# A change to a kernel

A Trainium2 kernel in raw Bass. Each change is traced through the code before it is run; then its result is given, and at the end why.

## The inputs

From the reference program:

~~~python
kernel_name = 'mk_perceiver_d1_seqx_r4_3e5853'
~~~

The reference program's inputs, by name, type and shape:

~~~text
x: float32 [16, 64, 256]
ctx_1024: float32 [16, 256, 256]
mask_BxS2_bk0: bool [16, 256]
L0_xattn_Wq: float32 [256, 256]
L0_xattn_Wkv: float32 [256, 512]
L0_xattn_Wproj: float32 [256, 256]
L0_xattn_bproj: float32 [256]
L0_attn_norm_w: float32 [256]
L0_attn_norm_b: float32 [256]
L0_attn_in_proj_w: float32 [1024, 256]
L0_attn_conv_w: float32 [512, 1, 4]
L0_attn_conv_b: float32 [512]
L0_attn_x_proj_w: float32 [33, 512]
L0_attn_dt_w: float32 [512, 1]
L0_attn_dt_b: float32 [512]
L0_attn_A_log: float32 [512, 16]
L0_attn_D_skip: float32 [512]
L0_attn_out_proj_w: float32 [256, 512]
L0_ffn_w_gate: float32 [1024, 256]
L0_ffn_w_up: float32 [1024, 256]
L0_ffn_w_down: float32 [256, 1024]
~~~

## The kernel

This version passes the check below. Parts that the changes do not touch are left out, as marked.

~~~python
from contextlib import ExitStack
import concourse.bass as bass
from concourse import mybir
ALU = mybir.AluOpType
ACT = mybir.ActivationFunctionType
AX = mybir.AxisListType.X
F32 = mybir.dt.float32
BF16 = mybir.dt.bfloat16
U8 = mybir.dt.uint8
P = 128
B, L, D = 16, 64, 256
LK = 256
H, HD = 16, 16
KD = D // P
NT = B * L // P
TK = 2 * LK
UNITS = 8
DI, DS, DC = 512, 16, 4
NC = DI // P
TG = 512
NG = B * L // TG
SG = TG // L
FI = 1024
NFI = FI // P
# ... lines 25 to 28 left out
VEC_CONVW, VEC_CONVB, VEC_DTW, VEC_DTB, VEC_D, VEC_ALOG, VEC_NW, VEC_NB = 0, 16, 20, 24, 28, 32, 96, 98
NVEC = 100
CON_ID, CON_PAR, CON_M64 = 0, 128, 130
NROWS = DS + 1
NCON = CON_M64 + L
B_ROW = 96
NH, GT = 2, TG // P
HN = DS // NH
HU = 2 * HN * L
NHU = NG * NC * NH * GT
NSLOT = NG * NC * NH
RING_H, RING_X = 4, 5
LAG_ACC = 3
PE, ACTE, DVE, POOL, SP = "tensor", "scalar", "vector", "pool", "sync"
LAG_TURN, LAG_VALUES = 1, 3
LAG_INVERT, LAG_COPY_ODD, LAG_COPY_EVEN = 1, 3, 3
PE_KEYS0, PE_KEYS1, PE_QUERIES_IN, PE_QUERIES, PE_VALS0 = 0, 2, 2, 3, 4
PE_VALS1, PE_PROJECT, PE_SCAN_IN = 5, 3, 6
# ... lines 47 to 51 left out
class Tile:
    def __init__(self, i, c):
        self.i, self.c, self.par = i, c, c % 2
        self.t = i * 2 + c
        self.half = i + c // 2
    def step(self, n):
        return Tile(self.i, self.c + n)
def build(nc, x, ctx_t, mask, wq, wkv, wproj, bproj, vecs, cons, win, wall, wout, wg, wu, wd, out):
    with ExitStack() as ctx:
        def sb(name, shape, dt=F32):
            return ctx.enter_context(nc.sbuf_tensor(name, shape, dt))
        from_one = {e: [] for e in (PE, ACTE, DVE, POOL, SP)}
        def sem(name, by=None):
            s = ctx.enter_context(nc.semaphore(name))
            if by is not None:
                from_one[by].append(s)
            return s
        con = sb("con", [P, NCON])
        vec = sb("vec", [P, NVEC])
        ident = con[:, CON_ID:CON_ID + P]
# ... lines 72 to 75 left out
        xnt = sb("xnt", [P, KD, NT * P])
# ... lines 77 to 90 left out
        a_neg = sb("a_neg", [P, NC, DS])
        zst = sb("zst", [P, NG, GT, DI])
        xc = sb("xc", [P, RING_X, TG])
        delta = sb("delta", [P, RING_X, TG])
        u_sb = sb("u_sb", [P, 2, TG])
        ones = u_sb[:, 0, 0:P]
        yz = sb("yz", [P, 2, TG])
        bsb = yz[:, 1]
        o_even = yz[:, 0, 0:D].rearrange("p (g q) -> p g q", g=4)
        att = yz[:, 0, D:2 * D].rearrange("p (g q) -> p g q", g=4)
        dtb = sb("dtb", [P, TG])
        bounce = nc.dram_tensor("bounce", (NG, NROWS, TG), F32).ap()
        bt = sb("bt", [P, GT, NH, HN])
        wgq = sb("wgq", [P, KD, FI], BF16)
        wuq = sb("wuq", [P, KD, FI], BF16)
        wdq = sb("wdq", [P, NFI, D], BF16)
        wsum = sb("wsum", [P, 3])
        wmean = sb("wmean", [P, 3])
        winv = sb("winv", [P, 3])
        both = sb("both", [P, 26624])
        def first_use(at, n):
            return both[:, at:at + n]
        q2 = first_use(0, 1024).rearrange("p (a k b r q) -> p a k b r q", a=2, k=KD, b=2, r=2)
        sm = first_use(3072, 4096).rearrange("p (a n) -> p a n", a=UNITS)
        kt_sb = first_use(7168, 2048).rearrange("p (a k n) -> p a k n", a=2, k=KD)
        v_sb = first_use(9216, 2048).rearrange("p (a b k d) -> p a b k d", a=2, b=2, k=2)
# ... lines 117 to 124 left out
        xn1t = first_use(25344, 256).rearrange("p (k t) -> p k t", k=KD)
        wproj_sb = first_use(25600, 512).rearrange("p (k n) -> p k n", k=KD)
        bproj_sb = first_use(26112, 256)
        da = [both[:, 4096 * k:4096 * (k + 1)] for k in range(2)]
# ... lines 129 to 135 stand in the diff
        f_hqtb = [dtb[:, P * (2 + k):P * (3 + k)].bitcast(BF16).rearrange("p (k t) -> p k t", k=KD)
                  for k in range(2)]
        f_s = [sb(f"f_s{t}", [P, 16]) for t in range(NT)]
        f_sg = [xc[:, 2 * k:2 * k + 2].rearrange("p a t -> p (a t)") for k in range(2)]
        f_gu = [zst[:, 0, 2 * k:2 * k + 2].rearrange("p a t -> p (a t)") for k in range(2)]
        f_gi = [delta[:, 2 * k:2 * k + 2].rearrange("p a t -> p (a t)") for k in range(2)]
        f_gqb = [bd[:, 0, k].bitcast(BF16) for k in range(2)]
        f_gqtb = [bd[:, 1, k].bitcast(BF16).rearrange("p (k t) -> p k t", k=NFI) for k in range(2)]
# ... lines 144 to 149 left out
        ps = ctx.enter_context(nc.psum_tensor("ps", [P, 8 * 512], F32))
        def bank(k, n=1):
            return ps[:, 512 * k:512 * (k + n)]
# ... lines 153 to 162 left out
        ln_stats = [sem(f"ln_stats{n}", DVE) for n in range(3)]
        ln_mv = [sem(f"ln_mv{n}", DVE) for n in range(3)]
        ln_ve = [sem(f"ln_ve{n}", POOL) for n in range(3)]
        ln_rstd = [sem(f"ln_rstd{n}", POOL) for n in range(3)]
        ln_out = [sem(f"ln_out{n}", DVE) for n in range(3)]
        xb_ready = sem("xb_ready", POOL)
        x1t_ready, x1t_sb = sem("x1t_ready", PE), sem("x1t_sb", ACTE)
        q_ready, q2_ready = sem("q_ready", PE), sem("q2_ready", DVE)
        k_ready = [sem("k_ready0", PE), sem("k_ready1", PE)]
        k_sb = [sem("k_sb0", ACTE), sem("k_sb1", DVE)]
        v_ready = [sem("v_ready0", PE), sem("v_ready1", PE)]
        v_in_sb = [sem("v_in_sb0", ACTE), sem("v_in_sb1", DVE)]
        maskf_ready = sem("maskf_ready", DVE)
        s_ready = sem("s_ready", PE)
        masked = sem("masked", DVE)
        expd = sem("expd", ACTE)
        rden_ready = sem("rden_ready", DVE)
        normed = sem("normed", POOL)
        pt_ready = sem("pt_ready", PE)
        pt_in_sb = [sem("pt_in_sb0", ACTE), sem("pt_in_sb1", DVE)]
        pv_done = sem("pv_done", PE)
        o_even_ready, att_ready = sem("o_even_ready", DVE), sem("att_ready", DVE)
        proj_ready, y1_ready = sem("proj_ready", PE), sem("y1_ready", DVE)
        resid_ready = sem("resid_ready", POOL)
        x3t_ready, xnt_ready = sem("x3t_ready", PE), sem("xnt_ready", ACTE)
        w_abs, w_sum, w_mean = sem("w_abs", ACTE), sem("w_sum"), sem("w_mean")
        w_inv, w_step = sem("w_inv"), sem("w_step")
        a_exp, a_ready = sem("a_exp"), sem("a_ready")
        inproj_ready, z_sb = sem("inproj_ready", PE), sem("z_sb", ACTE)
        conv_step, xc_ready = sem("conv_step", DVE), sem("xc_ready", ACTE)
        z_silu = sem("z_silu", ACTE)
# ... lines 194 to 203 stand in the diff
        outproj_ready, x2_ready = sem("outproj_ready", PE), sem("x2_ready", DVE)
        f_st, f_ve, f_rs = sem("f_st", DVE), sem("f_ve", POOL), sem("f_rs", POOL)
        f_xn, f_max, f_cl = sem("f_xn", POOL), sem("f_max", DVE), sem("f_cl", DVE)
        f_inv, f_sgs = sem("f_inv", DVE), sem("f_sgs", DVE)
        f_hi_ready, f_hq = sem("f_hi_ready", POOL), sem("f_hq", POOL)
        f_hqt, f_hqt_sb = sem("f_hqt", PE), sem("f_hqt_sb", ACTE)
        f_gate, f_up, f_silu = sem("f_gate", PE), sem("f_up", PE), sem("f_silu", ACTE)
        f_min2, f_max2 = sem("f_min2", DVE), sem("f_max2", DVE)
        f_gu_ready, f_cl2, f_inv2 = sem("f_gu_ready", DVE), sem("f_cl2", DVE), sem("f_inv2", DVE)
        f_a, f_os, f_gi_ready = sem("f_a", DVE), sem("f_os", DVE), sem("f_gi_ready", ACTE)
        f_gq, f_gqt, f_gqt_sb = sem("f_gq", DVE), sem("f_gqt", PE), sem("f_gqt_sb", ACTE)
        f_down, f_out = sem("f_down", PE), sem("f_out", DVE)
# ... lines 216 to 218 left out
        def count(n):
            return (max(n, 0) if isinstance(n, int) else n) + 1
# ... lines 221 to 223 left out
        def lagged(tile, u, lag, first, fn, only=None):
# ... lines 225 to 250 left out
        def _(sp):
# ... lines 252 to 274 left out
            for g in range(NG):
# ... lines 276 to 285 left out
                for nh in range(NH):
                    for tt in range(GT):
# ... lines 288 to 290 left out
                        rows = bounce[g, nh * HN:(nh + 1) * HN, tt * P:(tt + 1) * P]
# ... lines 292 to 302 left out
        def _(pe):
            start(pe, PE)
            def scores(tile, u):
# ... lines 306 to 311 left out
                for bb in range(2):
                    for v in (u, u + 1):
                        rows = slice(32 * (v % 4), 32 * (v % 4) + 32)
                        mm = pe.matmul(bank(v % 2)[:, bb * LK:(bb + 1) * LK],
# ... lines 316 to 327 left out
            def values(tile, u):
# ... lines 329 to 335 left out
                for bb in range(2):
                    for kt in range(2):
                        for j in range(4):
                            mm = pe.matmul(o_ps[32 * j:32 * j + 32, (hf * 2 + bb) * P:(hf * 2 + bb + 1) * P],
# ... lines 340 to 342 left out
            def keys(tile, hf):
# ... lines 344 to 348 left out
                for k in range(KD):
                    mm = pe.matmul(bank(6 - hf), wkv_sb[:, k, hf * P:(hf + 1) * P], ctx_sb[:, tile.par, k],
# ... lines 351 to 358 left out
            def queries(tile):
                pe.wait_ge(x1t_sb, count(tile.t + 1))
                pe.wait_ge(k_sb[0], count(tile.t + 1))
                for hf in range(KD):
                    for k in range(KD):
                        mm = pe.matmul(bank(6)[:, hf * P:(hf + 1) * P], wq_sb[:, k, hf * P:(hf + 1) * P],
                                       xn1t[:, k], start=k == 0, stop=k == KD - 1)
                mm.then_inc(q_ready, 1)
            def vals(tile, bb):
# ... lines 368 to 371 left out
                for kt in range(2):
                    for k in range(KD):
                        mm = pe.matmul(bank(5 + bb)[:, kt * D:(kt + 1) * D],
# ... lines 375 to 377 left out
            def project(tile, more):
# ... lines 379 to 381 left out
                for hf in range(KD):
                    mm = pe.matmul(bank(7)[:, 0:D], att[:, 2 * hf:2 * hf + 2].rearrange("p b q -> p (b q)"),
                                   wproj_sb[:, hf], start=hf == 0, stop=hf == KD - 1)
                mm.then_inc(proj_ready, 1)
            def scan_in(tile, b=7):
                pe.wait_ge(ln_out[2], count(tile.t + 1))
                for k in range(KD):
                    tr = pe.transpose(bank(b)[:, k * P:(k + 1) * P], xn3[:, k * P:(k + 1) * P], ident)
                tr.then_inc(x3t_ready, 1)
            def in_proj(g, m, k, free):
                if m == 0:
                    pe.wait_ge(loaded2, N_LOADED2)
                    pe.wait_ge(xnt_ready, count((g + 1) * GT * 2))
                pe.wait_ge(free[0], count(free[1]))
                for j in range(KD):
                    if m < NC:
                        mm = pe.matmul(bank(k), win_sb[:, j, m * P:(m + 1) * P], xnt[:, j, g * TG:(g + 1) * TG],
                                       start=j == 0, stop=j == KD - 1)
                    else:
                        at = (g * GT + m - NC) * P
                        mm = pe.matmul(bank(k), xnt[:, j, at:at + P], win_sb[:, j, DI:2 * DI],
                                       start=j == 0, stop=j == KD - 1)
                mm.then_inc(inproj_ready, 1)
# ... lines 405 to 458 left out
            t7 = Tile(0, NT - 1)
            for u in range(UNITS, UNITS + LAG_TURN):
                lagged(t7, u, LAG_TURN, False, turn_probs)
            for u in range(UNITS, UNITS + LAG_VALUES):
                lagged(t7, u, LAG_VALUES, False, values, (3, 7))
            def x_proj(g, c, k, free):
                pe.wait_ge(free[0], count(free[1]))
                pe.wait_ge(xc_ready, count(g * NC + c + 1))
                mm = pe.matmul(bank(k), wall_sb[:, c], xc[:, ring_x(g, c)], start=c == 0, stop=c == NC - 1)
                if c == NC - 1:
                    mm.then_inc(pr_ready, 1)
# ... lines 470 to 490 stand in the diff
                    pe.wait_ge(att_ready, count(NT))
                elif i == 1:
                    pe.wait_ge(bsb_ready, count(1))
                else:
                    pe.wait_ge(yz_ready, count(i - 1))
                pe.wait_ge(consts, N_LATE_CONSTS)
                pe.wait_ge(xc_ready, count(i + 1))
                for tt in range(GT):
                    mm = pe.matmul(bank(4 + i % 2)[:, tt * P:(tt + 1) * P],
                                   xc[:, i % RING_X, tt * P:(tt + 1) * P], diagd[:, i % NC],
                                   start=tt == 0, stop=False, skip_group_check=True)
                mm.then_inc(y_seed, 1)
            def inflow(hu):
                e = Half(hu)
                if hu < 2:
                    pe.wait_ge(masked, count(NT * 16))
                    pe.wait_ge(pt_in_sb[0], count(NT * 4))
# ... lines 508 to 522 stand in the diff
                e = Half(hu)
                pe.wait_ge(g_ready, count(hu + 1))
                for n in range(HN):
                    mm = pe.matmul(bank(4 + e.idx % 2)[:, e.tt * P:(e.tt + 1) * P], h_sb[:, hu % RING_H, n * P:(n + 1) * P], ident, start=False,
                                   stop=e.nh == NH - 1 and n == HN - 1, is_transpose=True, skip_group_check=True)
                mm.then_inc(y_acc, 1)
            def turn_gated(g, tt, k, free):
                pe.wait_ge(free[0], count(free[1]))
                pe.wait_ge(yz_ready, count(g * NC + NC))
                for c in range(NC):
                    tr = pe.transpose(bank(k)[:, c * P:(c + 1) * P], zst[:, g, tt, c * P:(c + 1) * P], ident)
                tr.then_inc(yzt_ready, 1)
            def out_proj(g, half, k, free):
                pe.wait_ge(free[0], count(free[1]))
                for tt in (2 * half, 2 * half + 1):
                    pe.wait_ge(yz_sb, count(g * GT + tt + 1))
                    for c in range(NC):
                        mm = pe.matmul(bank(k)[:, tt % 2 * D:(tt % 2 + 1) * D], yz[:, tt % 2, c * P:(c + 1) * P],
                                       wout_sb[:, c], start=c == 0, stop=c == NC - 1)
                    mm.then_inc(outproj_ready, 1)
            def out_proj_of(g, tt, k):
                pe.wait_ge(x2_ready, count(g * GT + tt // 2 * 2))
                pe.wait_ge(yz_sb, count(g * GT + tt + 1))
                for c in range(NC):
                    mm = pe.matmul(bank(k)[:, tt % 2 * D:(tt % 2 + 1) * D], yz[:, tt % 2, c * P:(c + 1) * P],
                                   wout_sb[:, c], start=c == 0, stop=c == NC - 1)
                mm.then_inc(outproj_ready, 1)
# ... lines 550 to 556 stand in the diff
                    pe.wait_ge(yz_ready, count(NG * NC - 1))
                for j in range(KD):
                    tr = pe.transpose(f_turn(k)[:, j * P:(j + 1) * P], f_hqb[t % 2][:, j * P:(j + 1) * P], identb[:])
                tr.then_inc(f_hqt, 1)
            def gates(t):
                pe.wait_ge(f_hqt_sb, count(max(t + 1, 2)))
                pe.wait_ge(f_silu, count(t))
                for n in range(2):
                    for j in range(KD):
                        mm = pe.matmul(bank(6 + n), f_hqtb[t % 2][:, j], wgq[:, j, n * 512:(n + 1) * 512],
                                       start=j == 0, stop=j == KD - 1)
                mm.then_inc(f_gate, 1)
            def up(t):
# ... lines 570 to 572 left out
                for n in range(2):
                    for j in range(KD):
                        mm = pe.matmul(bank(n), f_hqtb[t % 2][:, j], wuq[:, j, n * 512:(n + 1) * 512],
                                       start=j == 0, stop=j == KD - 1)
                mm.then_inc(f_up, 1)
            def activations(t):
                if t == 0:
                    pe.wait_ge(yz_ready, count(NG * NC))
# ... lines 581 to 586 left out
            def down(t):
                pe.wait_ge(f_gqt_sb, count(t + 1))
                if t == 0:
                    pe.wait_ge(yz_sb, count(NG * GT))
                pe.wait_ge(f_out, count(t))
                for j in range(NFI):
                    mm = pe.matmul(f_down_ps, f_gqtb[t % 2][:, j], wdq[:, j], start=j == 0, stop=j == NFI - 1)
                mm.then_inc(f_down, 1)
            pe.wait_ge(w_step, 9)
            for c in range(NC):
                x_proj(0, c, 5, (z_sb, NC - 1))
# ... lines 598 to 637 stand in the diff
                    in_proj(1, 5, 6, (bt_sb, 2))
# ... lines 639 to 658 stand in the diff
                    turn_gated(0, 2, 6, (yz_sb, 2))
                if hu == 46:
                    turn_gated(0, 3, 7, (x2_ready, 2))
# ... lines 662 to 670 stand in the diff
                    turn_input(0, 6)
                    turn_input(1, 7)
# ... lines 673 to 723 left out
        def _(act):
# ... lines 725 to 753 left out
            def copy_xnt(tile, b=7):
                act.wait_ge(x3t_ready, count(tile.t + 1))
                for k in range(KD):
                    act.activation(xnt[:, k, bass.ds(tile.t * P, P)], bank(b)[:, k * P:(k + 1) * P], ACT.Identity,
                                   scale=vec[:, VEC_NW + k:VEC_NW + k + 1], bias=vec[:, VEC_NB + k:VEC_NB + k + 1]
                                   ).then_inc(xnt_ready, 1)
# ... lines 760 to 784 left out
            def copy_gates(g, tt, k):
                act.wait_ge(inproj_ready, count(g * 2 * NC + NC + tt + 1))
                act.activation(zst[:, g, tt], bank(k), ACT.Copy).then_inc(z_sb, 1)
            def make_a():
                act.wait_ge(loaded2, N_LOADED2)
                act.activation(a_neg[:], a_neg[:], ACT.Exp).then_inc(a_exp, 1)
                act.wait_ge(a_exp, 1)
                act.mul(a_neg[:], a_neg[:], -1.0).then_inc(a_ready, 1)
# ... lines 793 to 798 left out
            def silu_xc(g, c):
                act.wait_ge(conv_step, count((g * NC + c) * DC + DC))
                act.activation(xc[:, ring_x(g, c)], xc[:, ring_x(g, c)], ACT.Silu).then_inc(xc_ready, 1)
            def silu_gates(g):
                act.wait_ge(z_sb, count(g * NC + NC))
                gates = zst[:, g].rearrange("p t d -> p (t d)")
                act.activation(gates, gates, ACT.Silu).then_inc(z_silu, 1)
            def copy_pr(g, k):
                act.wait_ge(pr_ready, count(g + 1))
# ... lines 808 to 820 stand in the diff
                if n == 0:
                    if sl < 2:
                        act.wait_ge(da_zero, count(sl + 1))
                    else:
                        act.wait_ge(h_ready, count(GT * (sl - 1)))
                    act.wait_ge(delta_ready, count(idx + 1))
                act.activation(da[sl % 2].rearrange("p (a n s t) -> p a n s t", a=GT, n=HN, s=2)[:, :, n, :, 1:L],
                               delta[:, idx % RING_X].rearrange("p (a s t) -> p a s t", a=GT, s=2)[:, :, :, 1:L],
                               ACT.Exp, scale=a_neg[:, c, nh * HN + n:nh * HN + n + 1]).then_inc(da_ready, 1)
# ... lines 830 to 839 stand in the diff
                if g == 0 and tt < 2:
                    act.wait_ge(bt_ready, count(NG))
                    act.wait_ge(bounced, 16 * NG)
# ... lines 843 to 845 left out
                act.activation(yz[:, tt % 2], bank(k), ACT.Copy).then_inc(yz_sb, 1)
# ... lines 847 to 853 left out
            for u in range(UNITS, UNITS + LAG_COPY_EVEN):
                lagged(Tile(0, NT - 1), u, LAG_COPY_EVEN, False, copy_pt, (0, 2, 4, 6))
            copy_gates(0, 2, 5)
            copy_gates(0, 3, 6)
            for c in range(2, NC):
# ... lines 859 to 890 stand in the diff
            copy_gates(1, 3, 6)
            slot(8)
            slot(9)
            silu_gates(1)
            slot(10)
            slot(11)
# ... lines 897 to 905 left out
            def silu_gate(t):
# ... lines 907 to 909 left out
                act.activation(f_sg[t % 2], bank(6, 2), ACT.Silu, scale=f_s[t][:, C_SG:C_SG + 1]).then_inc(f_silu, 1)
            def round_inner(t):
                act.wait_ge(f_a, count(t + 1))
                act.wait_ge(f_gq, count(t - 1))
                act.activation(f_gi[t % 2], f_gu[t % 2], ACT.Copy, scale=f_s2[t][:, C_A:C_A + 1], bias=MAGIC
                               ).then_inc(f_gi_ready, 1)
            def copy_inner(t):
                act.wait_ge(f_gqt, count(t + 1))
                act.wait_ge(f_down, count(t - 1))
                act.activation(f_gqtb[t % 2].rearrange("p k t -> p (k t)"), bank(5).bitcast(BF16)[:, 0:FI], ACT.Copy
# ... lines 920 to 926 stand in the diff
            round_inner(0)
            silu_gate(2)
# ... lines 929 to 958 left out
        def _(dve):
# ... lines 960 to 1102 left out
            def late_constants():
                dve.tensor_copy(identb[:], ident).then_inc(consts, 1)
                for c in range(NC):
                    dve.tensor_scalar(diagd[:, c], ident, vec[:, VEC_D + c:VEC_D + c + 1], None, ALU.mult
                                      ).then_inc(consts, 1)
            def convolve(g, c):
                acc = xc[:, ring_x(g, c)].rearrange("p (s t) -> p s t", s=SG)
                inner = bank(7 - c % 2 if g else 5 + c % 2).rearrange("p (s t) -> p s t", s=SG)
# ... lines 1111 to 1117 stand in the diff
                    w = vec[:, VEC_CONVW + c * DC + tap:VEC_CONVW + c * DC + tap + 1]
                    if back == 0:
                        dve.tensor_scalar(acc, inner, w, vec[:, VEC_CONVB + c:VEC_CONVB + c + 1], ALU.mult,
                                          ALU.add).then_inc(conv_step, 1)
                    else:
                        dve.wait_ge(conv_step, count((g * NC + c) * DC + back))
                        dve.scalar_tensor_tensor(acc[:, :, back:], inner[:, :, 0:L - back], w, acc[:, :, back:],
                                                 ALU.mult, ALU.add).then_inc(conv_step, 1)
# ... lines 1126 to 1136 left out
            t7 = Tile(0, NT - 1)
            for u in range(UNITS, UNITS + max(LAG_INVERT, LAG_COPY_ODD)):
                lagged(t7, u, LAG_INVERT, False, invert_sums)
                lagged(t7, u, LAG_COPY_ODD, False, copy_pt, (1, 3, 5, 7))
            def scan(hu):
                e = Half(hu)
                if hu == 0:
                    dve.wait_ge(v_ready[1], count(NT))
# ... lines 1145 to 1151 stand in the diff
            def gate(i):
                g, c = i // NC, i % NC
                dve.wait_ge(y_acc, count(NH * GT * (i + 1)))
                dve.wait_ge(z_silu, count(g + 1))
                gates = zst[:, g, :, c * P:(c + 1) * P]
                dve.tensor_tensor(gates, bank(4 + i % 2).rearrange("p (t d) -> p t d", t=GT), gates, ALU.mult
                                  ).then_inc(yz_ready, 1)
            def copy_b(g, k):
                dve.wait_ge(bt_ready, count(g + 1))
# ... lines 1161 to 1170 stand in the diff
                for tt in (2 * half, 2 * half + 1):
                    r = resid[:, g * GT + tt]
                    dve.wait_ge(outproj_ready, count(g * GT + 2 * half + 2))
                    dve.tensor_tensor(r, bank((6 if half else 7) if g == 0 else 3)
                                      [:, tt % 2 * D:(tt % 2 + 1) * D], r, ALU.add).then_inc(x2_ready, 1)
            def input_row(t):
                return resid[:, t]
            def ffn_statistics(t):
                s = f_s[t]
                dve.wait_ge(x2_ready, count(t + 1))
# ... lines 1181 to 1184 left out
            def input_scale(t):
# ... lines 1186 to 1189 left out
                dve.tensor_reduce(col(C_M), f_h[t % 2], AX, ALU.max, apply_absolute_value=True).then_inc(f_max, 1)
                dve.wait_ge(f_max, count(t + 1))
                dve.tensor_scalar(col(C_CL), col(C_M), EPS, 1.0 / 127.0, ALU.max, ALU.mult).then_inc(f_cl, 1)
                dve.wait_ge(f_cl, count(t + 1))
                dve.reciprocal(col(C_INV), col(C_CL)).then_inc(f_inv, 1)
                dve.tensor_scalar(col(C_SG, 2), wmean[:, 0:2], col(C_CL), None, ALU.mult).then_inc(f_sgs, 1)
# ... lines 1196 to 1201 left out
            def least(t):
# ... lines 1203 to 1207 left out
                dve.scalar_tensor_tensor(f_s2[t][:, C_M2:C_M2 + 1], f_s2[t][:, C_MIN:C_MIN + 1], -1.0,
                                         f_s2[t][:, C_MAX:C_MAX + 1], ALU.mult, ALU.max).then_inc(f_max2, 1)
            def inner_scale(t):
# ... lines 1211 to 1215 left out
                dve.tensor_scalar(col(C_CL2), col(C_M2), up_scale, EPS, ALU.mult, ALU.max).then_inc(f_cl2, 1)
# ... lines 1217 to 1219 left out
                dve.tensor_scalar(col(C_A), col(C_INV2), up_scale, 127.0, ALU.mult, ALU.mult).then_inc(f_a, 1)
# ... lines 1221 to 1226 left out
            def output(t):
# ... lines 1228 to 1230 left out
                dve.scalar_tensor_tensor(f_o[t % 2][:], f_down_ps, f_s2[t][:, C_OUT:C_OUT + 1], input_row(t),
                                         ALU.mult, ALU.add).then_inc(f_out, 1)
            pick_heads(t7)
            add_proj(t7)
            dve.wait_ge(pv_done, count(NT * 2))
            dve.wait_ge(v_ready[1], count(NT))
# ... lines 1237 to 1250 stand in the diff
                    c = (9, 10, 13, 14).index(hu)
                    convolve(1, c)
                if hu % (NH * GT) == 3 and hu > NH * GT:
# ... lines 1254 to 1276 stand in the diff
                    input_scale((48, 51).index(hu))
            dve.wait_ge(yzt_ready, count(GT))
# ... lines 1279 to 1333 left out
        def _(pool):
# ... lines 1335 to 1346 left out
            def normalise(tile, u):
                pool.wait_ge(rden_ready, count(tile.t * 8 + (u + 1)))
                pool.sem_inc(passed, 1)
                for q in range(2):
                    s = sm[:, u, q * LK:(q + 1) * LK]
                    pool.tensor_scalar(s, s, rden[:, u, q:q + 1], 1.0, ALU.mult, ALU.mult).then_inc(normed, 1)
# ... lines 1353 to 1375 left out
            t7 = Tile(0, NT - 1)
            def spread_b(g, nh, tt):
                pool.wait_ge(bt_sb, count(g + 1))
                if g:
                    pool.wait_ge(db_ready, count((NC - 1) * NH * GT + nh * GT + tt + 1))
                pool.tensor_tensor(
                    bd[:, nh, tt].rearrange("p (n t) -> p n t", n=HN),
                    con[:, CON_M64:CON_M64 + L].unsqueeze(1).broadcast_to([P, HN, L]),
                    bt[:, tt, nh].unsqueeze(2).broadcast_to([P, HN, L]),
                    ALU.mult).then_inc(bd_ready, 1)
            def weigh(hu):
                e = Half(hu)
                pool.wait_ge(h_ready, count(hu + 1))
                pool.wait_ge(c_loaded[e.block], 16 * (e.g + 1))
                h = h_sb[:, hu % RING_H]
                pool.tensor_tensor(h, h, cb[:, e.nh, e.tt], ALU.mult).then_inc(g_ready, 1)
# ... lines 1392 to 1398 stand in the diff
                s = f_s[t]
                pool.wait_ge(f_st, count(t * 2 + 2))
                pool.tensor_tensor(s[:, C_VE:C_VE + 1], s[:, C_MV + 1:C_MV + 2], eps[:], ALU.add).then_inc(f_ve, 1)
                pool.wait_ge(f_ve, count(t + 1))
                pool.tensor_tensor(s[:, C_RS:C_RS + 1], s[:, C_VE:C_VE + 1], neg_half[:], ALU.pow).then_inc(f_rs, 1)
                pool.wait_ge(f_rs, count(t + 1))
                pool.wait_ge(f_hi_ready, count(t - 1))
                pool.tensor_scalar(f_h[t % 2], resid[:, t], s[:, C_MV:C_MV + 1], s[:, C_RS:C_RS + 1], ALU.subtract,
                                   ALU.mult).then_inc(f_xn, 1)
            def round_input(t):
                pool.wait_ge(f_inv, count(t + 1))
                pool.wait_ge(f_hq, count(t - 1))
                pool.tensor_scalar(f_hi[t % 2], f_h[t % 2], f_s[t][:, C_INV:C_INV + 1], MAGIC, ALU.mult, ALU.add
                                   ).then_inc(f_hi_ready, 1)
                if t == 0:
                    pool.wait_ge(delta_ready, count(NG * NC))
                pool.wait_ge(f_hi_ready, count(t + 1))
                pool.wait_ge(f_hqt, count(t - 1))
                pool.tensor_scalar(f_hqb[t % 2], f_hi[t % 2], MAGIC, 127.0, ALU.subtract, ALU.min).then_inc(f_hq, 1)
            pool.wait_ge(s_ready, count(NT * 8))
            pool.wait_ge(pt_ready, count(NT * 8))
            pool.wait_ge(w_step, 9)
            for k in range(2):
# ... lines 1422 to 1433 stand in the diff
                if hu in (2, 5, 7):
                    u_of(0, (2, 5, 7).index(hu) + 1)
                if hu in (23, 24, 36, 39):
                    u_of(1, (23, 24, 36, 39).index(hu))
                if 27 <= hu < 27 + NH * GT:
                    spread_b(1, (hu - 27) // GT, (hu - 27) % GT)
# ... lines 1440 to 1455 left out
def kernel(**inputs):
# ... lines 1457 to 1463 left out
    def rows(v):
# ... lines 1465 to 1504 left out
~~~

## The check

Each version is built for the chip and then run in the instruction-level simulator with its race detector on. The run must end, and the outputs must be finite and agree with the reference within bounds. A version can fail by a data race, a semaphore race, a deadlock, NaN or inf, wrong values, a read of memory that it has not written, or a refusal by the build. The simulator fills memory that was never written with NaN and refuses most reads of bytes that still belong to an earlier tile. The race detector takes semaphore waits and drains, with what follows from them, as order. Queue order serves between TensorE's matmuls and transposes, except in the row-tile case below; on another engine it does not order a compute instruction's write after an earlier compute instruction's read, whatever the distance. It also counts as data races, when nothing orders them, two engines on one PSUM bank and 32-partition quadrant, reads included; two matmuls from different row tiles of one tiling mode into one bank and quadrant; and two Pool instructions in which different Q7 cores both read or both write the same 16 partitions, the cores being counted from each operand's start partition. A wait on an engine's compute instruction covers its earlier compute instructions. Most reads of SBUF or PSUM bytes last written under another tensor's name are refused, padding included.

## Change 1, to the kernel above

~~~diff
--- before.py
+++ after.py
@@ -129,7 +129,7 @@
         cb = both[:, 8192:16384].rearrange("p (h t n) -> p h t n", h=NH, t=GT)
         bd = both[:, 16384:20480].rearrange("p (h t n) -> p h t n", h=NH, t=GT)
         h_sb = both[:, 20480:24576].rearrange("p (k n) -> p k n", k=RING_H)
-        ut = both[:, 24576:26624].rearrange("p (i s d) -> p i s d", i=2, s=SG)
+        ut = both[:, 24576:25600].rearrange("p (i t d) -> p i t d", i=2, t=GT)
         f_h = [sb(f"f_h{k}", [P, D])[:] for k in range(2)]
         f_hi = [sb(f"f_hi{k}", [P, D])[:] for k in range(2)]
         f_hqb = [dtb[:, P * k:P * (k + 1)].bitcast(BF16) for k in range(2)]
@@ -194,10 +194,11 @@
         pr_ready, bsb_ready = sem("pr_ready", PE), sem("bsb_ready", ACTE)
         bounced, dt_loaded, delta_ready = sem("bounced"), sem("dt_loaded"), sem("delta_ready", ACTE)
         bt_ready, bt_sb, bd_ready = sem("bt_ready", PE), sem("bt_sb", DVE), sem("bd_ready", POOL)
+        u_first = sem("u_first", DVE)
         u_ready, ut_ready = sem("u_ready", POOL), sem("ut_ready", PE)
         ut_dve, ut_act = sem("ut_dve", DVE), sem("ut_act", ACTE)
         c_loaded = [sem(f"c_loaded{n}") for n in range(NH * GT)]
-        da_zero, da_ready = sem("da_zero", POOL), sem("da_ready", ACTE)
+        da_zero, da_ready, da_first = sem("da_zero", POOL), sem("da_ready", ACTE), sem("da_first", ACTE)
         db_ready, h_ready = sem("db_ready", PE), sem("h_ready", DVE)
         g_ready, y_seed, y_acc = sem("g_ready", POOL), sem("y_seed", PE), sem("y_acc", PE)
         yz_ready, yzt_ready, yz_sb = sem("yz_ready", DVE), sem("yzt_ready", PE), sem("yz_sb", ACTE)
@@ -470,21 +471,18 @@
             def turn_b(g, k, free):
                 pe.wait_ge(free[0], count(free[1]))
                 pe.wait_ge(bsb_ready, count(g + 1))
-                rows = ident[:, B_ROW:B_ROW + DS].rearrange("p (h r n) -> p h r n", h=NH, r=2)
-                for s in range(SG):
-                    for r in range(2):
-                        out_v = bank(k)[L * r:L * (r + 1), 0:GT * DS].rearrange("p (t h s n) -> p t h s n", t=GT, h=NH, s=2)
-                        mm = pe.matmul(out_v[:, s // 2, :, s % 2], bsb[:, s * L:(s + 1) * L], rows[:, :, r],
-                                       start=True, stop=True)
+                for tt in range(GT):
+                    mm = pe.matmul(bank(k)[:, tt * DS:(tt + 1) * DS], bsb[:, tt * P:(tt + 1) * P],
+                                   ident[:, B_ROW:B_ROW + DS], start=True, stop=True)
                 mm.then_inc(bt_ready, 1)
-            def turn_u(i, half, k, free):
+            def turn_u(i, k, free):
                 pe.wait_ge(free[0], count(free[1]))
-                pe.wait_ge(u_ready, count(i + 1))
-                for s in range(4):
-                    at = (half * 4 + s) * L
-                    for r in range(2):
-                        mm = pe.matmul(bank(k)[L * r:L * (r + 1), s * P:(s + 1) * P],
-                                       u_sb[:, i % 2, at:at + L], ident, start=True, stop=True)
+                if i == 0:
+                    pe.wait_ge(u_first, count(1))
+                else:
+                    pe.wait_ge(u_ready, count(i))
+                for tt in range(GT):
+                    mm = pe.transpose(bank(k)[:, tt * P:(tt + 1) * P], u_sb[:, i % 2, tt * P:(tt + 1) * P], ident)
                 mm.then_inc(ut_ready, 1)
             def seed(i):
                 if i == 0:
@@ -508,15 +506,16 @@
                     pe.wait_ge(pt_in_sb[1], count(NT * 4))
                 pe.wait_ge(h_ready, count(hu - 1))
                 if e.idx in (2, 3):
-                    pe.wait_ge(ut_act, count((e.idx - 2) * 2 + e.tt // 2 + 1))
+                    pe.wait_ge(ut_act, count(e.idx - 1))
                 else:
-                    pe.wait_ge(ut_dve, count((e.idx if e.idx < 2 else e.idx - 2) * 2 + e.tt // 2 + 1))
+                    pe.wait_ge(ut_dve, count(e.idx + 1 if e.idx < 2 else e.idx - 1))
                 pe.wait_ge(bd_ready, count(e.g * NH * GT + e.block + 1))
-                for s in range(2):
-                    for r in range(2):
-                        out_v = bank(2 * (hu % 2) + r).rearrange("p (n s t) -> p n s t", s=2, t=L)
-                        mm = pe.matmul(out_v[:, :, s], ut[L * r:L * (r + 1), e.idx % 2, 2 * e.tt + s],
-                                       bd[L * r:L * (r + 1), e.nh, e.tt, s * HN // 2 * L:(s + 1) * HN // 2 * L],
+                for r in range(2):
+                    for s in range(2):
+                        half = s ^ r
+                        out_v = bank(2 * (hu % 2) + half).rearrange("p (n s t) -> p n s t", s=2, t=L)
+                        mm = pe.matmul(out_v[:, :, s], ut[L * s:L * (s + 1), e.idx % 2, e.tt],
+                                       bd[L * s:L * (s + 1), e.nh, e.tt, half * HN // 2 * L:(half + 1) * HN // 2 * L],
                                        start=True, stop=True, skip_group_check=True)
                 mm.then_inc(db_ready, 1)
             def accumulate(hu):
@@ -550,7 +549,8 @@
             def turn_input(t, k):
                 pe.wait_ge(f_hq, count(t + 1))
                 if t < 2:
-                    pe.wait_ge(ut_dve, count(2 * (NG * NC - 2)))
+                    pe.wait_ge(x2_ready, count(GT))
+                    pe.wait_ge(ut_dve, count(NG * NC - 2))
                 else:
                     pe.wait_ge(f_hqt_sb, count(t))
                 if t == 2:
@@ -598,40 +598,36 @@
             pe.wait_ge(xnt_ready, count(NT * 2 - 2))
             project(t7, False)
             turn_b(0, 3, (pt_in_sb[1], NT * 4))
-            turn_u(0, 0, 6, (z_sb, NC))
-            turn_u(0, 1, 7, (y1_ready, NT))
-            seed(0)
-            seed(1)
+            turn_u(0, 6, (z_sb, NC))
             for hu in range(NHU):
                 inflow(hu)
+                if hu == 1:
+                    seed(0)
+                if hu == 2:
+                    seed(1)
                 if hu >= LAG_ACC:
                     accumulate(hu - LAG_ACC)
                 if hu == 4:
-                    turn_u(1, 0, 6, (ut_dve, 1))
-                if hu == 5:
-                    turn_u(1, 1, 7, (ut_dve, 2))
-                if hu == 7:
-                    pe.wait_ge(ut_dve, count(3))
-                    scan_in(t7, 6)
+                    turn_u(1, 6, (ut_dve, 1))
+                if hu == 6:
+                    pe.wait_ge(y1_ready, count(NT))
+                    scan_in(t7, 7)
                 if hu == 8:
-                    turn_u(2, 0, 7, (ut_dve, 4))
+                    turn_u(2, 6, (ut_dve, 2))
                 if hu == 9:
-                    turn_u(2, 1, 6, (xnt_ready, NT * 2))
-                    in_proj(1, 0, 7, (ut_act, 1))
+                    in_proj(1, 0, 7, (xnt_ready, NT * 2))
                 if hu == 10:
-                    in_proj(1, 1, 6, (ut_act, 2))
+                    in_proj(1, 1, 6, (ut_act, 1))
                 if hu == 12:
                     in_proj(1, 2, 7, (conv_step, (NC + 1) * DC))
                 if hu == 13:
                     in_proj(1, 3, 6, (conv_step, (NC + 2) * DC))
                 if hu == 16:
-                    turn_u(3, 0, 6, (conv_step, (NC + 4) * DC))
+                    turn_u(3, 6, (conv_step, (NC + 4) * DC))
                 if hu in (16, 17, 18, 19):
                     x_proj(1, hu - 16, 7, (conv_step, (NC + 3) * DC))
-                if hu == 18:
-                    turn_u(3, 1, 6, (ut_act, 3))
                 if hu == 21:
-                    turn_b(1, 6, (ut_act, 4))
+                    turn_b(1, 6, (ut_act, 2))
                 if hu == 22:
                     in_proj(1, 4, 7, (bsb_ready, 2))
                 if hu == 23:
@@ -639,20 +635,16 @@
                 if hu == 24:
                     in_proj(1, 6, 7, (z_sb, NC + 1))
                 if hu == 26:
-                    turn_u(4, 0, 6, (z_sb, NC + 2))
+                    in_proj(1, 7, 6, (z_sb, NC + 2))
                 if hu == 27:
-                    turn_u(4, 1, 7, (z_sb, NC + 3))
-                if hu == 29:
-                    in_proj(1, 7, 6, (ut_dve, 5))
+                    turn_u(4, 7, (z_sb, NC + 3))
                 if hu == 34:
-                    turn_u(5, 0, 7, (ut_dve, 6))
-                    turn_u(5, 1, 6, (z_sb, 2 * NC))
+                    turn_u(5, 6, (z_sb, 2 * NC))
                 if hu == 40:
-                    turn_u(6, 0, 7, (ut_dve, 7))
-                    turn_u(6, 1, 6, (ut_dve, 8))
+                    turn_u(6, 7, (ut_dve, 3))
                 if hu == 43:
-                    turn_gated(0, 0, 7, (ut_dve, 9))
-                    turn_gated(0, 1, 6, (ut_dve, 10))
+                    turn_gated(0, 0, 7, (ut_dve, 5))
+                    turn_gated(0, 1, 6, (ut_dve, 4))
                 if hu == 44:
                     out_proj(0, 0, 7, (yz_sb, 1))
                 if hu == 45:
@@ -662,9 +654,7 @@
                 if hu == 47:
                     out_proj(0, 1, 6, (yz_sb, 3))
                 if hu == 49:
-                    turn_u(7, 0, 7, (yz_sb, 4))
-                if hu == 50:
-                    turn_u(7, 1, 6, (x2_ready, 4))
+                    turn_u(7, 7, (yz_sb, 4))
                 if hu % (NH * GT) == 5 and NH * GT <= hu < NHU - NH * GT:
                     seed(hu // (NH * GT) + 1)
                 if hu == 53:
@@ -808,13 +798,21 @@
                 act.wait_ge(bounced, 16 * g)
                 act.wait_ge(bt_ready, count(g))
                 act.activation(bsb, bank(k), ACT.Copy).then_inc(bsb_ready, 1)
-            def softplus(g):
+            def softplus(g, cs):
                 act.wait_ge(dt_loaded, 16 * (g + 1))
-                act.wait_ge(u_ready, count(g * NC))
-                for c in range(NC):
+                act.wait_ge(u_ready, count(g * NC - 1))
+                for c in cs:
                     act.activation(delta[:, ring_x(g, c)], dtb[:], ACT.Softplus,
                                    scale=vec[:, VEC_DTW + c:VEC_DTW + c + 1],
                                    bias=vec[:, VEC_DTB + c:VEC_DTB + c + 1]).then_inc(delta_ready, 1)
+            def decay_first(half):
+                act.wait_ge(da_zero, count(1))
+                act.wait_ge(delta_ready, count(1))
+                tts = slice(GT // 2 * half, GT // 2 * (half + 1))
+                for n in range(HN):
+                    act.activation(da[0].rearrange("p (a n s t) -> p a n s t", a=GT, n=HN, s=2)[:, tts, n, :, 1:L],
+                                   delta[:, 0].rearrange("p (a s t) -> p a s t", a=GT, s=2)[:, tts, :, 1:L],
+                                   ACT.Exp, scale=a_neg[:, 0, n:n + 1]).then_inc(da_ready if half else da_first, 1)
             def decay(sl, n):
                 idx, nh = sl // NH, sl % NH
                 g, c = idx // NC, idx % NC
@@ -830,10 +828,10 @@
             def slot(sl):
                 for n in range(HN):
                     decay(sl, n)
-            def copy_ut(i, half, k):
-                act.wait_ge(ut_ready, count(2 * i + half + 1))
+            def copy_ut(i, k):
+                act.wait_ge(ut_ready, count(i + 1))
                 act.wait_ge(db_ready, count(NH * GT * (i - 1)))
-                act.activation(ut[:, i % 2, half * 4:half * 4 + 4].rearrange("p s d -> p (s d)"), bank(k), ACT.Copy
+                act.activation(ut[:, i % 2].rearrange("p t d -> p (t d)"), bank(k), ACT.Copy
                                ).then_inc(ut_act, 1)
             def copy_yz(g, tt, k):
                 act.wait_ge(yzt_ready, count(g * GT + tt + 1))
@@ -859,32 +857,29 @@
                 silu_xc(0, c)
             copy_pr(0, 5)
             silu_gates(0)
-            softplus(0)
+            softplus(0, [0])
             act.wait_ge(a_ready, 1)
             act.wait_ge(pv_done, count(NT * 2))
             act.wait_ge(v_ready[1], count(NT))
             act.wait_ge(w_step, 9)
             act.wait_ge(proj_ready, count(NT))
-            slot(0)
+            decay_first(0)
+            decay_first(1)
             slot(1)
+            softplus(0, range(1, NC))
             slot(2)
-            copy_xnt(Tile(0, NT - 1), 6)
-            copy_ut(2, 0, 7)
-            copy_ut(2, 1, 6)
+            copy_xnt(Tile(0, NT - 1), 7)
+            copy_ut(2, 6)
             slot(3)
             slot(4)
             for c in range(NC):
                 silu_xc(1, c)
-            copy_ut(3, 0, 6)
-            for n in range(4):
-                decay(5, n)
-            copy_ut(3, 1, 6)
-            for n in range(4, HN):
-                decay(5, n)
+            copy_ut(3, 6)
+            slot(5)
             copy_pr(1, 7)
             slot(6)
             copy_gates(1, 0, 7)
-            softplus(1)
+            softplus(1, range(NC))
             copy_gates(1, 1, 6)
             copy_gates(1, 2, 7)
             slot(7)
@@ -920,7 +915,7 @@
                                ).then_inc(f_gqt_sb, 1)
             act.wait_ge(y_seed, count(NG * NC))
             silu_gate(0)
-            act.wait_ge(u_ready, count(NG * NC))
+            act.wait_ge(u_ready, count(NG * NC - 1))
             act.wait_ge(db_ready, count(NHU))
             silu_gate(1)
             copy_input(2, 4)
@@ -1111,7 +1106,7 @@
                 dve.wait_ge(inproj_ready, count(g * 2 * NC + c + 1))
                 if g and c:
                     dve.wait_ge(y_seed, count(c))
-                    dve.wait_ge(u_ready, count(c))
+                    dve.wait_ge(u_ready, count(c - 1))
                     dve.wait_ge(pr_ready, count(1))
                 for back in range(DC):
                     tap = DC - 1 - back
@@ -1145,7 +1140,10 @@
                     dve.wait_ge(q_ready, count(NT))
                     dve.wait_ge(w_step, 9)
                 dve.wait_ge(db_ready, count(hu + 1))
-                dve.wait_ge(da_ready, count(HN * (e.slot + 1)))
+                if hu < GT // 2:
+                    dve.wait_ge(da_first, count(HN))
+                else:
+                    dve.wait_ge(da_ready, count(HN * (e.slot + 1)))
                 dve.wait_ge(y_acc, count(hu - RING_H + 1))
                 dve.tensor_tensor_scan(h_sb[:, hu % RING_H], da[e.slot % 2][:, e.tt * HU:(e.tt + 1) * HU],
                                        bank(2 * (hu % 2), 2), 0.0, ALU.mult, ALU.add).then_inc(h_ready, 1)
@@ -1161,10 +1159,10 @@
                 if g:
                     dve.wait_ge(bd_ready, count(NH * GT))
                 dve.tensor_copy(bt[:].rearrange("p t h n -> p (t h n)"), bank(k)[:, 0:GT * DS]).then_inc(bt_sb, 1)
-            def copy_ut(i, half, k):
-                dve.wait_ge(ut_ready, count(2 * i + half + 1))
+            def copy_ut(i, k):
+                dve.wait_ge(ut_ready, count(i + 1))
                 dve.wait_ge(db_ready, count(NH * GT * (i - 1)))
-                dve.tensor_copy(ut[:, i % 2, half * 4:half * 4 + 4].rearrange("p s d -> p (s d)"), bank(k)
+                dve.tensor_copy(ut[:, i % 2].rearrange("p t d -> p (t d)"), bank(k)
                                 ).then_inc(ut_dve, 1)
             def add_scan(g, half):
                 dve.wait_ge(resid_ready, count(NT))
@@ -1237,14 +1235,16 @@
             dve.wait_ge(q_ready, count(NT))
             dve.wait_ge(proj_ready, count(NT))
             copy_b(0, 3)
-            copy_ut(0, 0, 6)
-            copy_ut(0, 1, 7)
+            dve.wait_ge(delta_ready, count(1))
+            dve.wait_ge(xc_ready, count(1))
+            dve.tensor_tensor(u_sb[:, 0], delta[:, 0], xc[:, 0], ALU.mult).then_inc(u_first, 1)
+            copy_ut(0, 6)
             for hu in range(NHU):
                 scan(hu)
                 if hu == 1:
                     norm_y1(t7)
-                if hu in (5, 6):
-                    copy_ut(1, hu - 5, 1 + hu)
+                if hu == 5:
+                    copy_ut(1, 6)
                 if hu == 4:
                     norm_z(t7)
                 if hu in (9, 10, 13, 14):
@@ -1254,23 +1254,18 @@
                     gate(hu // (NH * GT) - 1)
                 if hu == 21:
                     copy_b(1, 6)
-                if hu in (27, 28):
-                    copy_ut(4, hu - 27, 6 if hu == 27 else 7)
-                if hu == 34:
-                    copy_ut(5, 0, 7)
-                    copy_ut(5, 1, 6)
-                if hu == 40:
-                    copy_ut(6, 0, 7)
+                if hu == 28:
+                    copy_ut(4, 7)
+                if hu == 35:
+                    copy_ut(5, 6)
                 if hu == 41:
-                    copy_ut(6, 1, 6)
+                    copy_ut(6, 7)
                 if hu == 44:
                     add_scan(0, 0)
                 if hu == 47:
                     add_scan(0, 1)
-                if hu == 49:
-                    copy_ut(7, 0, 7)
                 if hu == 50:
-                    copy_ut(7, 1, 6)
+                    copy_ut(7, 7)
                 if hu in (45, 46, 49, 50):
                     ffn_statistics((45, 46, 49, 50).index(hu))
                 if hu in (48, 51):
@@ -1392,7 +1387,7 @@
             def u_of(g, c):
                 pool.wait_ge(delta_ready, count(g * NC + c + 1))
                 pool.wait_ge(xc_ready, count(g * NC + c + 1))
-                pool.wait_ge(ut_ready, count(2 * (g * NC + c - 1)))
+                pool.wait_ge(ut_ready, count(g * NC + c - 1))
                 pool.tensor_tensor(u_sb[:, c % 2], delta[:, ring_x(g, c)], xc[:, ring_x(g, c)], ALU.mult
                                    ).then_inc(u_ready, 1)
             def normal_input(t):
@@ -1422,12 +1417,10 @@
                 pool.memset(da[k].rearrange("p (s t) -> p s t", t=L)[:, :, 0:1], 0.0).then_inc(da_zero, 1)
             spread_b(0, 0, 0)
             rstds(1, t7)
-            u_of(0, 0)
-            spread_b(0, 0, 1)
+            for b in range(1, NH * GT):
+                spread_b(0, b // GT, b % GT)
             for hu in range(NHU - 1):
                 weigh(hu)
-                if hu < NH * GT - 2:
-                    spread_b(0, (hu + 2) // GT, (hu + 2) % GT)
                 if hu == 2:
                     rstds(2, t7)
                     pool_resid(t7)
~~~

### Trace

1. The hunks, in order.
- `ut` shrinks to `both[:, 24576:25600]`, shaped (2, GT, 128).
- New semaphores `u_first` (DVE) and `da_first` (ACT).
- `turn_b`: four matmuls of 16 columns on all partitions. `turn_u`: four transposes, one `ut_ready` per index, index 0 waits on `u_first`.
- `inflow`: new `ut_act`/`ut_dve` counts; operand partitions follow `s`, the bank follows `half = s ^ r`.
- `turn_input`: adds `x2_ready` 4, `ut_dve` becomes 6.
- PE schedule: seeds move to hu 1 and 2; banks 6 and 7 are reassigned.
- ACT: `softplus` takes a list, `decay_first` is new, `copy_ut` is one copy, `u_ready` counts drop by one.
- DVE: `convolve` and `scan` waits, `copy_ut`, a new product into `u_sb[:, 0]`, a new schedule.
- Pool: `u_of` count, `u_of(0, 0)` removed, all eight `spread_b(0, ...)` come before the loop.

2. Shapes. `ut` holds 1024 floats = 2 × 4 × 128, so `ut[:, i % 2]` is 512 floats, one bank. Each `turn_u` transpose turns [128 channels, 128 tokens] fp32 into 128 columns; four fill the bank. `turn_b` writes columns 0 to 63 as (tt, 16), and `bt` is (GT, NH, HN) = 4 × 2 × 8 = 64 in that order. Every `turn_b` operand starts at partition 0 with 128 rows. The sizes agree.

3. Values in `inflow`. HN = 8, so a `bd` block is 8 × 64 = 512 columns and each `half` takes 256: states 0 to 3 or 4 to 7. `out_v[:, :, s]` is 4 × 64 = 256 columns. Partitions `64*s` to `64*s+63` of `ut` and `bd` hold the tokens of sequence `s` of tile `tt`. Bank `half` therefore receives states `4*half` onward in (n, s, t) order, which matches the `da` view "(a n s t)". Every matmul has `start=True` and none accumulates, so clearing the written-bits loses no sum. The arithmetic is right.

4. Row tiles in `inflow`. The Trainium skill, "TensorE: Matmul & The Clock Gate", states that the row tile position comes from the partition where the operands start. Here `ut[L * s:L * (s + 1), ...]` starts at 0 for s = 0 and at 64 for s = 1, with K = 64 and M = 128 in all four matmuls, so the tiling mode is the same. Trip hu = 0:
- r=0, s=0: half 0, bank 0, row tile 0.
- r=0, s=1: half 1, bank 1, row tile 64.
- r=1, s=0: half 1, bank 1, row tile 0.
- r=1, s=1: half 0, bank 0, row tile 64.

Trip hu = 1 does the same on banks 2 and 3; hu = 32 returns to banks 0 and 1, and hu = 63 uses 2 and 3. In the old code both the bank and the partitions followed `r`, so each bank saw one row tile only. Does anything order the two writes into one bank now? The printed loop has no wait inside it, and the only increment is `mm.then_inc(db_ready, 1)` after the fourth matmul. All four outputs cover partitions 0 to 127, so they share every quadrant. The Trainium skill, "PSUM — Partial Sum Buffer", states that different row tiles must not access one bank at the same time, that software has to synchronise them, and that disjoint columns do not avoid a collision. The check does not accept queue order across row tiles. The second and third matmuls, adjacent in the queue, write bank 1 from row tiles 64 and 0; the first and fourth do so in bank 0. This is a data race on every schedule, from hu = 0.

5. Is `inflow(0)` reached? DVE runs `copy_b(0, 3)` after `bt_ready` 1, then the product after `delta_ready` 1, which `softplus(0, [0])` gives with `u_ready` at `count(-1)`, equal to `count(0)`. PE `turn_u(0, 6, ...)` follows `u_first`, DVE `copy_ut(0, 6)` gives `ut_dve` 1, and Pool `spread_b(0, 0, 0)` gives `bd_ready` 1 after `bt_sb` 1. No cycle lies in these waits.

6. The new DVE product. Both inputs are SBUF at partition 0, written by ACT under `delta_ready` 1 and `xc_ready` 1, both awaited. The output covers `ones`, whose readers are in lines left out; `w_step` 9 precedes it through `x_proj`, `pr_ready`, `copy_pr` and `softplus`. Later writers of its operands: `u_of(0, 2)` waits on `ut_ready` 1, which follows `u_first`. `convolve(1, 1)` rewrites `xc` slot 0 with only `u_ready` `count(0)`, but DVE has waited on `ut_ready` 1 in `copy_ut(0, 6)`, which covers the product. `convolve(1, 2)` and `convolve(1, 3)` wait for 1 and 2, that is `u_of(0, 1)` and `u_of(0, 2)`. `softplus(1, ...)` waits for 3, which covers slots 1 and 2 directly and slot 0 through `ut_ready` 1.

7. `decay_first`. Half 0 writes tiles 0 and 1 and raises `da_first` to 8; scans 0 and 1 wait for 8. Half 1 raises `da_ready` to 8, the value for slot 0 at hu 2 and 3. Later slots add 8 each, ending at 128. `slot(1)` needs `delta_ready` 1; `slot(2)` needs 2, given by `softplus(0, range(1, NC))` just before it. The class `Half` is left out.

8. Copy counts. `ut_dve` reaches 1 to 6 for indices 0, 1, 4, 5, 6, 7 and `ut_act` 1, 2 for indices 2, 3. `inflow` asks 1, 2 on DVE, 1, 2 on ACT, then 3 to 6, and `turn_input` asks 6. Pool gives seven `u_ready`, matching `NG * NC - 1`. `u_of(1, 3)` waits on `ut_ready` 6, the transpose of index 5, the last reader of `u_sb[:, 1]`.

9. Banks 6 and 7, these writes against the last reader.
- Bank 6: hu 4 `ut_dve` 1; hu 8 `ut_dve` 2; hu 10 `ut_act` 1; hu 21 `ut_act` 2; hu 26 `z_sb` 6 (`copy_gates(1, 1, 6)`); hu 34 `z_sb` 8; hu 43 `ut_dve` 4; hu 53 `x2_ready` 4.
- Bank 7: hu 6 `y1_ready` 8; hu 9 `xnt_ready` 16; hu 27 `z_sb` 7; hu 40 `ut_dve` 3; hu 43 `ut_dve` 5; hu 49 `yz_sb` 4; hu 53 `ut_dve` 6.

Each wait names the reader of that bank. The copies on DVE come after scans 5, 28, 35, 41 and 50, ahead of inflows 8, 32, 40, 48 and 56.

10. Seeds and early spreads. `seed(0)` and `seed(1)` stand before `accumulate(0)` at hu 3, in TensorE queue order with full 128-row operands. The eight `spread_b` calls write separate blocks of `bd` and no longer follow a `weigh`; the first users of those bytes are in lines left out.

11. Weighing. Shapes, counts and bank hand-overs close, and no deadlock or illegal operand appears in the printed lines. The early writes to `bd` cannot be decided, and a fault there would also be a data race. The row-tile conflict of step 4 is certain and arrives at the first `inflow`. The forecast is a failure by data race on PSUM banks 0 and 1.

Verdict before the run: it fails with a data race (chance of passing: 6 in 100).

### Result

The version failed with a data race.

~~~text
PsumBankConflict: PSUM bank conflict (core 0): PE WRITE(ps) and the earlier PE WRITE(ps) both use PSUM bank 1, partitions 0-31, and nothing orders them: the earlier instruction is PE instruction #845 and engine PE is only synchronized with PE instructions through #843. PSUM collision: two Tensor Engine matmuls from different row tiles (stationary operands at SBUF partitions 64 and 0, tiling mode 64x128) write the same PSUM bank quadrant (partitions 0-127 and 0-127) without ordering. The PE array runs different row tiles of one tiling mode concurrently; on trn2 this is NRT error 1004 (PSUM_COLLISION) at 4 or more fp32 columns per matmul and silently wrong sums at 1-2 columns.
Prior Instruction I-1380 :  PE Matmult out=[dt.float32@ps_set+576:[[4096, 128], [128, 4], [1, 64]]] in=[dt.float32@both_set+1720576:[[26624, 64], [1, 256]], dt.float32@both_set+1728512:[[26624, 64], [1, 128]]] start_tensor_calc=True stop_tensor_calc=True tile_size=(64, 128) tile_position=(64, 0) 
Current Instruction I-1381 :  PE Matmult out=[dt.float32@ps_set+512:[[4096, 128], [128, 4], [1, 64]]] in=[dt.float32@both_set+16640:[[26624, 64], [1, 256]], dt.float32@both_set+24576:[[26624, 64], [1, 128]]] start_tensor_calc=True stop_tensor_calc=True tile_size=(64, 128) tile_position=(0, 0) 
~~~

## Trying a fix

Step 4 found this fault: I-1380 is its `r=0, s=1` matmul (partition 64, `ps_set+576`), I-1381 its `r=1, s=0` matmul (partition 0, `ps_set+512`), both in bank 1. The first and fourth conflict likewise in bank 0. A repair can order the two passes over `r`.

~~~diff
--- before.py
+++ after.py
@@ -200,4 +200,5 @@
         c_loaded = [sem(f"c_loaded{n}") for n in range(NH * GT)]
         da_zero, da_ready, da_first = sem("da_zero", POOL), sem("da_ready", ACTE), sem("da_first", ACTE)
+        db_half = sem("db_half", PE)
         db_ready, h_ready = sem("db_ready", PE), sem("h_ready", DVE)
         g_ready, y_seed, y_acc = sem("g_ready", POOL), sem("y_seed", PE), sem("y_acc", PE)
@@ -518,4 +519,7 @@
                                        bd[L * s:L * (s + 1), e.nh, e.tt, half * HN // 2 * L:(half + 1) * HN // 2 * L],
                                        start=True, stop=True, skip_group_check=True)
+                    if r == 0:
+                        mm.then_inc(db_half, 1)
+                        pe.wait_ge(db_half, count(hu + 1))
                 mm.then_inc(db_ready, 1)
             def accumulate(hu):
~~~

Each `inflow` now waits for its first two matmuls before the other row tile enters either bank; inside a pass the banks differ. `db_half` rises once per trip, as `db_ready` does, so `count(hu + 1)` fits, and the next increment follows the wait on the same engine. No cycle arises. What remains is a second fault hidden until now, most likely the early `spread_b` writes into bytes whose first users are left out. Chance of passing: 80 in 100.

The patched version passed the check.

The patched version passed: the conflicts on both banks are gone, no deadlock arose, and the second fault that the forecast named, a guess at left-out lines, did not show. That `count(hu + 1)` fits also rests on left-out lines: `count` adds one, so `db_half` has to begin at one, and the body of `start` is not printed. The patch cures the fault; it was not run on a chip. It gives up the overlap of the two passes over `r` in each `inflow` and keeps the rest of the change. Ordering the passes is not the only possible repair: a layout that gives each bank one row tile, as before the change, would also meet the rule.

## Why change 1 failed

The rule is in the check and in the Trainium skill, "PSUM — Partial Sum Buffer": queue order does not separate matmuls of different row tiles of one tiling mode on one bank and quadrant, so software has to order them. Before the change, bank and partitions both followed `r`, so each bank had one row tile. With 256 columns per matmul, the skill page and the message give error 1004 on trn2 (not run on a chip).

The trace in hindsight. Step 4 decided it, by running hu = 0 by hand with row tile and bank for each matmul. The conflict on bank 0 that it also named is not in the message; the patched version orders that pair with the same wait. Steps 6, 7 and 10 rested on left-out lines: the readers of `ones`, the class `Half`, the first users of the `bd` bytes. The patched version leaves the DVE product, `decay_first` and the early `spread_b` calls as the change wrote them, and it passed, so the check found no fault there.

To carry over. When a change alters which partitions the operands of sub-128-row matmuls start at, or which bank they write, list row tile and bank for each matmul of one trip. Within one tiling mode, each bank and quadrant must see one row tile unless a semaphore wait or a drain, or what follows from them, orders the writes; disjoint columns do not help.
